# A change to a kernel

A Trainium2 kernel in raw Bass. Each change is traced through the code before it is run; then its result is given, and at the end why.

## The inputs

From the reference program:

~~~python
kernel_name = 'mk_metaformer_d2_conv_nhwc128_1ede7b'
~~~

The reference program's inputs, by name, type and shape:

~~~text
x: float32 [1, 256, 256, 128]
L0_conv_w_q: float32 [128, 128]
L0_conv_w_k: float32 [128, 128]
L0_conv_w_v: float32 [128, 128]
L0_conv_w_o: float32 [128, 128]
L0_conv_w_bias: float32 [128, 4]
L0_ffn_W: float32 [128, 128]
L0_ffn_V: float32 [128, 128]
L0_ffn_gamma: float32 [128]
L0_ffn_beta: float32 [128]
L1_conv_in_w: float32 [512, 128]
L1_conv_conv_w: float32 [256, 4]
L1_conv_conv_b: float32 [256]
L1_conv_x_w: float32 [40, 256]
L1_conv_dt_w: float32 [256, 8]
L1_conv_dt_b: float32 [256]
L1_conv_A_log: float32 [256, 16]
L1_conv_D: float32 [256]
L1_conv_out_w: float32 [128, 256]
L1_ffn_W: float32 [128, 128]
L1_ffn_V: float32 [128, 128]
L1_ffn_gamma: float32 [128]
L1_ffn_beta: float32 [128]
~~~

## The kernel

This version passes the check below. Parts that the changes do not touch are left out, as marked.

~~~python
import concourse.bass as bass
from concourse import mybir
from contextlib import ExitStack
fp32 = mybir.dt.float32
bf16 = mybir.dt.bfloat16
i32 = mybir.dt.int32
ACT = mybir.ActivationFunctionType
ALU = mybir.AluOpType
AX = mybir.AxisListType
NT = 65536
CH = 512
DH = 32
NS = 16
class Queues:
    def __init__(self, nc, ctx, slots):
        self.nc = nc
        self.eng = {"pe": nc.tensor, "act": nc.scalar, "dve": nc.vector, "pool": nc.gpsimd, "sp": nc.sync}
        names = ["pe", "act", "dve", "pool"] + slots
        self.sem = {n: ctx.enter_context(nc.semaphore("s_" + n)) for n in names}
        nums = [s.num for s in self.sem.values()]
        assert nums == list(range(nums[0], nums[0] + len(nums)))
        self.range = range(nums[0], nums[-1] + 1)
        self.count = {n: 0 for n in names}
        self.seen = {e: {} for e in self.eng}
        self.buf = {}
    def w(self, e, *toks):
        for tok in toks:
            if tok is None:
                continue
            if isinstance(tok, list):
                self.w(e, *tok)
                continue
            n, v = tok
            if self.seen[e].get(n, 0) < v:
                self.eng[e].wait_ge(self.sem[n], v)
                self.seen[e][n] = v
    def t(self, e, ins):
        self.count[e] += 1
        ins.then_inc(self.sem[e], 1)
        return (e, self.count[e])
    def dma(self, slot, out, in_, e="sp"):
        self.count[slot] += 16
        self.eng[e].dma_start(out, in_).then_inc(self.sem[slot], 16)
        return (slot, self.count[slot])
    def take(self, name):
        toks = self.buf.get(name)
        assert toks != "busy", name
        self.buf[name] = "busy"
        return toks
    def free(self, name, *toks):
        self.buf[name] = list(toks)
    def settle(self):
        for n, v in self.count.items():
            if v:
                self.w("pool", (n, v))
        self.nc.all_engine_barrier(sem_only=True)
        self.nc.gpsimd.sem_clear(self.range)
        self.nc.all_engine_barrier(sem_only=True)
        self.count = {n: 0 for n in self.count}
        self.seen = {e: {} for e in self.eng}
        self.buf = {k: (v if v == "busy" else None) for k, v in self.buf.items()}
def peeled(nc, n, body):
    body(0, True, False)
    with nc.Fori(1, n - 1) as i:
        body(i, False, False)
    body(n - 1, False, True)
def step(gens, k=1):
    for g in gens:
        for _ in range(k):
            next(g, None)
def finish(g):
    for _ in g:
        pass
def program(nc, a, phases=(0, 1, 2, 3, 4, 5)):
    with ExitStack() as root:
        def sbr(name, shape, dt=fp32):
            return root.enter_context(nc.sbuf_tensor(name, shape, dt))
        slots = ["ld0", "ld1", "le0", "le1", "lf0", "lf1", "st0", "st1", "su0", "su1", "sv0", "sv1", "c0"]
        q = Queues(nc, root, slots)
        w, t, take, free = q.w, q.t, q.take, q.free
        pe, act, dve, pool = nc.tensor, nc.scalar, nc.vector, nc.gpsimd
        ID = sbr("ID", [128, 128])
        CM = sbr("CM", [128, 128])
        JM = sbr("JM", [128, 128])
        EPS = sbr("EPS", [128, 2])
        STATS = sbr("STATS", [128, 128, 6])
        BN = sbr("BN", [128, 8])
        VEC = sbr("VEC", [128, 4])
# ... lines 89 to 94 left out
        q.settle()
        def layernorm(X, ready, psA, psB, sq, rs, out, eps, outfree=()):
            w("pe", ready, take(psA[0]))
            ta = t("pe", pe.matmul(psA[1][:, :], CM[:, :], X, start=True, stop=True))
# ... lines 99 to 128 left out
        def phase0(ctx):
            def sb(name, shape, dt=fp32):
                return ctx.enter_context(nc.sbuf_tensor(name, shape, dt))
            act.preload_act_table_set("natural_log_exp_and_others")
            WB = sb("WB", [128, 4])
            q.dma("c0", WB[:, :], a["w_bias"])
            XR = [sb(f"XR{k}", [128, 4, 128]) for k in range(2)]
            XT = [sb(f"XT{k}", [128, CH]) for k in range(2)]
            XH = [sb(f"XH{k}", [128, CH]) for k in range(2)]
            SQ = [sb(f"SQ{k}", [128, CH]) for k in range(2)]
            RS = [sb(f"RS{k}", [128, CH]) for k in range(2)]
            BS = [sb(f"BS{k}", [4, CH]) for k in range(2)]
            PS = [ctx.enter_context(nc.psum_tensor(f"P0_{k}", [128, CH], fp32)) for k in range(8)]
            q.settle()
            def chunk(off, p):
                w("sp", take(f"XR{p}"))
                tl = q.dma(f"ld{p}", XR[p][:, :, :], a["x"][bass.ds(off, CH), :].rearrange("(g p) c -> p g c", p=128))
# ... lines 146 to 174 left out
            U = 8
# ... lines 176 to 185 left out
        def phase1(ctx):
            def sb(name, shape, dt=fp32):
                return ctx.enter_context(nc.sbuf_tensor(name, shape, dt))
            act.preload_act_table_set("natural_log_exp_and_others")
            WQ, WK, WV, WO, FW = (sb(n, [128, 128]) for n in ("WQ", "WK", "WV", "WO", "FW0"))
            for tile, name in ((WQ, "w_q"), (WK, "w_k"), (WV, "w_v"), (WO, "w_o"), (FW, "L0_WT")):
                q.dma("c0", tile[:, :], a[name])
            NB = sb("NB", [128, 2, 4, 256])
# ... lines 194 to 199 left out
            QT = [sb(f"QT{k}", [128, CH]) for k in range(2)]
            KT = [sb(f"KT{k}", [128, CH]) for k in range(2)]
            VS = [sb(f"VS{k}", [128, 4, 128]) for k in range(2)]
            SS = [sb(f"SS{k}", [128, 2, 256]) for k in range(3)]
            PP = [sb(f"PP{k}", [128, 2, 256]) for k in range(3)]
            MN = [sb(f"MN{k}", [128, 8]) for k in range(3)]
            PT = [sb(f"PT{k}", [128, CH]) for k in range(2)]
            AT = sb("AT", [128, CH])
            T0 = [sb(f"T0{k}", [128, CH]) for k in range(2)]
            SQ = sb("ASQ", [128, CH])
            RS = sb("ARS", [128, CH])
            UU = sb("AUU", [128, CH])
            WX = [sb(f"AWX{k}", [128, CH]) for k in range(2)]
            PS = [ctx.enter_context(nc.psum_tensor(f"P1_{k}", [128, CH], fp32)) for k in range(8)]
            psS, psT, psO, psF, psG = PS[0:3], PS[3:5], PS[5], PS[6], PS[7]
            q.settle()
            ready = {}
            def front(off, p):
                w("sp", take(f"XH{p}"))
                tl = q.dma(f"ld{p}", XHt[p][:, :], a["xhT"][:, bass.ds(off, CH)])
                yield
                w("pe", tl, take("psF"))
                tm = t("pe", pe.matmul(psF[:, :], WQ[:, :], XHt[p][:, :], start=True, stop=True))
                w("act", tm, take(f"QT{p}"))
                tq = t("act", act.activation(QT[p][:, :], psF[:, :], ACT.Copy, scale=-(DH ** -0.5)))
                free("psF", tq)
                yield
                w("pe", take("psF"))
                tm = t("pe", pe.matmul(psF[:, :], WK[:, :], XHt[p][:, :], start=True, stop=True))
                w("dve", tm, take(f"KT{p}"))
                tk = t("dve", dve.tensor_copy(KT[p][:, :], psF[:, :]))
                free("psF", tk)
                yield
                w("pe", take("psF"))
                for g in range(4):
                    tm = t("pe", pe.matmul(psF[:, 128 * g:128 * g + 128], XHt[p][:, 128 * g:128 * g + 128], WV[:, :],
                                           start=True, stop=True))
                free(f"XH{p}", tm)
                w("dve", tm, take(f"VS{p}"))
                tv = t("dve", dve.tensor_copy(VS[p][:, :, :].rearrange("p g c -> p (g c)"), psF[:, :]))
                free("psF", tv)
                ready["QKV", p] = [tq, tk, tv]
                w("sp", take(f"XT{p}"))
                ready["XT", p] = q.dma(f"le{p}", XTt[p][:, :], a["xT"][:, bass.ds(off, CH)])
                yield
            def tail(idx, off, p):
                w("dve", ready["O", p], take("AT"))
                ta = t("dve", dve.tensor_copy(AT[:, :], psO[:, :]))
                free("psO", ta)
                yield
                w("pe", ta, take("psG"))
                tm = t("pe", pe.matmul(psG[:, :], WO[:, :], AT[:, :], start=True, stop=True))
                free("AT", tm)
                w("dve", tm, ready["XT", p], take(f"T0{p}"))
                tx = t("dve", dve.tensor_tensor(out=T0[p][:, :], in0=psG[:, :], in1=XTt[p][:, :], op=ALU.add))
                free("psG", tx)
                free(f"XT{p}", tx)
                w("sp", tx)
                ts = q.dma(f"st{p}", a["t0T"][:, bass.ds(off, CH)], T0[p][:, :])
                yield
                of = take("UU")
                for tu in layernorm(T0[p][:, :], tx, ("psG", psG), ("psF", psF), ("SQ", SQ), ("RS", RS),
                                    UU[:, :], 1, [of]):
                    yield
                free(f"T0{p}", ts, tu)
                w("pe", tu, take("psG"))
                tm = t("pe", pe.matmul(psG[:, :], FW[:, :], UU[:, :], start=True, stop=True))
                free("UU", tm)
                w("act", tm, take(f"WX{p}"))
                tw = t("act", act.activation(WX[p][:, :], psG[:, :], ACT.Copy))
                free("psG", tw)
                yield
                w("dve", tw, take(f"STG{p}"))
                tb = t("dve", dve.bn_stats(STG[p][:, 0:6], WX[p][:, :]))
                w("sp", tw)
                ts = q.dma(f"su{p}", a["wx"][:, bass.ds(off, CH)], WX[p][:, :])
                free(f"WX{p}", ts, tb)
                w("sp", tb)
                ts = q.dma(f"sv{p}", a["stats"][:, bass.ds(idx * 6, 6)], STG[p][:, 0:6])
                free(f"STG{p}", ts)
                yield
            STG = [sb(f"STG{k}", [128, 8]) for k in range(2)]
# ... lines 282 to 319 left out
            def unit_c(u, p):
# ... lines 321 to 330 left out
                return tm
            def pair(p, side):
                for v in range(8 + 4):
                    if v < 8:
# ... lines 335 to 346 left out
            for n in ("QT0", "KT0", "VS0", "XT0"):
                q.buf[n] = "busy"
            def body(i, first, last):
                base = i * (2 * CH)
                ready.clear()
                ready["QKV", 0] = None
                ready["XT", 0] = None
                ready["XT", 1] = None
                ready["O", 1] = None
                side = [front(base + CH, 1)]
                if not first:
                    side.append(tail(i * 2 - 1, base - CH, 1))
                pair(0, side)
                for g in side:
                    finish(g)
                side = [tail(i * 2, base, 0)]
                if not last:
                    side.append(front(base + 2 * CH, 0))
                pair(1, side)
                for g in side:
                    finish(g)
                if last:
                    finish(tail(i * 2 + 1, base + CH, 1))
                q.settle()
            peeled(nc, NT // CH // 2, body)
        def load_stats():
            q.dma("c0", STATS[:, :, :].rearrange("p n s -> p (n s)"), a["stats"])
            q.settle()
        def phase2(ctx):
            def sb(name, shape, dt=fp32):
                return ctx.enter_context(nc.sbuf_tensor(name, shape, dt))
            load_stats()
            bn_final(0, 1)
            NCH, SL = 128, 128
            WV_ = NCH * SL
            VT = sb("VT0", [128, 128])
            Z = sb("Z", [128, WV_])
            Y = sb("Y", [128, WV_])
            ST = sb("ST", [128, NCH])
            DF = sb("DF", [128, NCH])
            DM = sb("DM", [128, 4])
            CAR = sb("CAR", [128, 1])
            FL = sb("FL", [128, 1], i32)
            TP = [sb(f"TP{k}", [128, 2048]) for k in range(2)]
            PS = [ctx.enter_context(nc.psum_tensor(f"P2_{k}", [128, NCH], fp32)) for k in range(3)]
# ... lines 392 to 397 left out
            with nc.Fori(0, NT // WV_) as i:
# ... lines 399 to 446 left out
                for k in range(8):
# ... lines 448 to 453 left out
                    fr[k % 2] = q.dma(f"st{k % 2}", a["x1T"][:, bass.ds(i * WV_ + 2048 * k, 2048)], TP[k % 2][:, :])
                q.settle()
        def mamba(ctx, back):
            def sb(name, shape, dt=fp32):
                return ctx.enter_context(nc.sbuf_tensor(name, shape, dt))
            tag = "b" if back else "f"
            IW = sb(tag + "IW", [128, 4, 128])
            WC = sb(tag + "WC", [128, 2, 4, 128])
            CWB = sb(tag + "CW", [128, 2, 8])
            XB = sb(tag + "XB", [128, 2, 128])
            DTW = sb(tag + "DTW", [128, 2, 128])
            AN = sb(tag + "AN", [128, 2, NS])
            OW = sb(tag + "OW", [128, 2, 128])
            SEL = sb(tag + "SEL", [128, 32, 128], bf16)
            SE = sb(tag + "SE", [128, 32])
            FW = sb(tag + "FW", [128, 128])
            NR = sb(tag + "NR", [128, 2, 128])
            PS = [ctx.enter_context(nc.psum_tensor(f"P{tag}_{k}", [128, CH], fp32)) for k in range(8)]
            psB, psC, psY, psM = PS[0:2], PS[2:3], PS[3:5], PS[5:8]
            q.dma("c0", IW[:, :, :], a["in_wT"].rearrange("c (g d) -> c g d", g=4))
            q.dma("c0", CWB[:, :, 0:4], a["conv_w"].rearrange("(g p) k -> p g k", g=2))
            for j, name in ((4, "conv_b"), (5, "dt_b"), (6, "Dv")):
                for g in range(2):
                    q.dma("c0", CWB[:, g, j:j + 1], a[name][128 * g:128 * g + 128, :])
            q.dma("c0", XB[:, :, :], a["xbc"].rearrange("(g p) n -> p g n", g=2))
            q.dma("c0", DTW[32:40, :, :], a["dt_wT"].rearrange("r (g d) -> r g d", g=2))
            q.dma("c0", AN[:, :, :], a["A_log"].rearrange("(g p) n -> p g n", g=2))
            q.dma("c0", OW[:, :, :], a["out_wT"].rearrange("(g p) n -> p g n", g=2))
            q.dma("c0", SE[:, :], a["sel"])
            q.dma("c0", NR[:, :, :], a["in_w"][0:256, :].rearrange("(g d) c -> d g c", g=2))
            q.dma("c0", FW[:, :], a["L1_WT"])
            act.preload_act_table_set("natural_log_exp_and_others")
            q.settle()
            ta = t("act", act.activation(AN[:, :, :], AN[:, :, :], ACT.Exp))
            w("dve", ta)
            t("dve", dve.tensor_scalar(AN[:, :, :], AN[:, :, :], -1.0, None, ALU.mult))
            t("dve", dve.tensor_copy(SEL[:, :, :], SE[:, :].rearrange("p (s o) -> p s o", o=1).to_broadcast([128, 32, 128])))
            TW = [sb(f"{tag}TW{k}", [128, 128]) for k in range(2)]
            fr, fp = [None, None], [None, None]
            for g in range(2):
                for k in range(4):
                    n = k % 2
                    w("dve", fr[n])
                    tk = t("dve", dve.tensor_scalar(TW[n][:, :], NR[:, g, :], CWB[:, g, k:k + 1], None, ALU.mult))
                    w("pe", tk, fp[n])
                    fr[n] = t("pe", pe.transpose(psM[n][:, 0:128], TW[n][:, :], ID[:, :]))
                    w("act", fr[n])
                    fp[n] = t("act", act.activation(WC[:, g, k, :], psM[n][:, 0:128], ACT.Copy))
            X1 = [sb(f"{tag}X1{k}", [128, CH]) for k in range(2)]
            XH = [sb(f"{tag}XH{k}", [128, CH + 3]) for k in range(2)]
            SQ = sb(tag + "SQ", [128, CH])
            RS = sb(tag + "RS", [128, CH])
            XC = [sb(f"{tag}XC{k}", [128, 2, CH]) for k in range(2)]
            ZG = [sb(f"{tag}ZG{k}", [128, 2, CH]) for k in range(2)]
            LB = [sb(f"{tag}LB{k}", [128, CH], bf16) for k in range(2)]
            R1 = sb(tag + "R1", [128, CH])
            D8 = sb(tag + "D8", [128, CH])
            V1 = sb(tag + "V1", [128, CH])
            V2 = sb(tag + "V2", [128, CH])
            V3 = sb(tag + "V3", [128, CH])
            DT = [sb(f"{tag}DT{k}", [128, 2, CH]) for k in range(2)]
            UT = [sb(f"{tag}UT{k}", [128, 2, CH]) for k in range(2)]
            H = sb(tag + "H", [128, NS, 2, CH])
            DA = [sb(f"{tag}DA{k}", [128, CH]) for k in range(4)]
            NDA = 4
            DB = [sb(f"{tag}DB{k}", [128, CH]) for k in range(3)]
            CS = [sb(f"{tag}CS{k}", [128, CH]) for k in range(3)]
            NHC = 6
            HC = [sb(f"{tag}HC{k}", [128, CH]) for k in range(NHC)]
            G1 = sb(tag + "G1", [128, 2, CH])
            G2 = sb(tag + "G2", [128, 2, CH])
            OU = [sb(f"{tag}OU{k}", [128, CH]) for k in range(2)]
            OF = [sb(f"{tag}OF{k}", [128, CH]) for k in range(2)]
            WX = [sb(f"{tag}WX{k}", [128, CH]) for k in range(2)]
            STG = [sb(f"{tag}STG{k}", [128, 8]) for k in range(2)]
            t("pool", pool.memset(H[:, :, :, :], 0.0))
            t("dve", dve.memset(XH[0][:, :], 0.0))
            t("dve", dve.memset(XH[1][:, :], 0.0))
            q.settle()
            rv = slice(None, None, -1) if back else slice(None)
            last_col = 0 if back else CH - 1
            ready = {}
            def ln1(X, ready_x, m, bank, cen, sq, rs, out, eps):
                w("pe", ready_x, take(m))
                ta = t("pe", pe.matmul(bank[:, :], CM[:, :], X, start=True, stop=True))
                yield None
                w("act", ta)
                tb = t("act", act.activation(sq[:, :], bank[:, :], ACT.Square))
                tc = t("act", act.activation(cen[:, :], bank[:, :], ACT.Copy))
                free(m, tc)
                yield None
                w("pe", tc, take(m))
                td = t("pe", pe.matmul(bank[:, :], JM[:, :], sq[:, :], start=True, stop=True))
                yield None
                w("act", td)
                te = t("act", act.activation(rs[:, :], bank[:, :], ACT.Ln, bias=EPS[:, eps:eps + 1]))
                free(m, te)
                w("act", te)
                tf = t("act", act.activation(rs[:, :], rs[:, :], ACT.Exp, scale=-0.5))
                yield None
                w("dve", tf)
                yield t("dve", dve.tensor_tensor(out=out, in0=cen[:, :], in1=rs[:, :], op=ALU.mult))
            def front(off, p):
                for _ in range(6 if back else 0):
                    yield
                w("sp", take(f"X1{p}"))
                tl = q.dma(f"ld{p}", X1[p][:, :], a["x1T"][:, bass.ds(off, CH)])
                if back:
                    w("sp", take(f"OF{p}"))
                    ready["OF", p] = q.dma(f"le{p}", OF[p][:, :], a["of"][:, bass.ds(off, CH)])
                for _ in range(4):
                    yield
                body = XH[p][:, 0:CH] if back else XH[p][:, 3:CH + 3]
                w("dve", take(f"XH{p}"))
                w("act", take("SQ"))
                for th in ln1(X1[p][:, :], tl, "M0", psM[0], R1, SQ, RS, body, 0):
                    yield
                free("SQ", th)
                o = XH[1 - p]
                if back:
                    tk = t("dve", dve.tensor_copy(XH[p][:, CH:CH + 3], o[:, 0:3]))
                else:
                    tk = t("dve", dve.tensor_copy(XH[p][:, 0:3], o[:, CH:CH + 3]))
                ready["X1", p] = tl
                if not back:
                    free(f"X1{p}", th)
                yield
                tms = []
                for g in range(2):
                    w("pe", tk, take(f"M{g}"))
                    for k in range(4):
                        s0 = 3 - k if back else k
                        tm = t("pe", pe.matmul(psM[g][:, :], WC[:, g, k, :], XH[p][:, s0:s0 + CH], start=(k == 0),
                                               stop=(k == 3)))
                        yield
                    tms.append(tm)
                w("act", take(f"XC{p}"))
                for g in range(2):
                    w("act", tms[g])
                    tx = t("act", act.activation(XC[p][:, g, :], psM[g][:, :], ACT.Silu, bias=CWB[:, g, 4:5]))
                    free(f"M{g}", tx)
                act.preload_act_table_set("natural_log_exp_and_others")
                yield
                tms = []
                for g in range(2):
                    w("pe", take(f"M{g}"))
                    tms.append(t("pe", pe.matmul(psM[g][:, :], IW[:, 2 + g, :], body, start=True, stop=True)))
                free(f"XH{p}", tms[1], tk)
                yield
                yield
                w("act", take(f"ZG{p}"))
                for g in range(2):
                    w("act", tms[g])
                    tg = t("act", act.activation(ZG[p][:, g, :], psM[g][:, :], ACT.Silu))
                    free(f"M{g}", tg)
                act.preload_act_table_set("natural_log_exp_and_others")
                yield
                w("pe", tx, take("M0"))
                for g in range(2):
                    tm = t("pe", pe.matmul(psM[0][:, :], XB[:, g, :], XC[p][:, g, :], start=(g == 0), stop=(g == 1)))
                yield
                w("act", tm, take(f"LB{p}"), take("D8"))
                tb = t("act", act.activation(LB[p][:, :], psM[0][:, :], ACT.Copy))
                td8 = t("act", act.activation(D8[32:40, :], psM[0][32:40, :], ACT.Copy))
                yield
                w("dve", tb, td8)
                tr = t("dve", dve.tensor_tensor(out=R1[64:128, :], in0=psM[0][64:128, :], in1=LB[p][64:128, :], op=ALU.subtract))
                free("M0", tr)
                w("dve", tr)
                tb = t("dve", dve.tensor_copy(LB[p][64:128, :], R1[64:128, :]))
                w("dve", tb)
                tr = t("dve", dve.tensor_tensor(out=R1[96:128, :], in0=R1[96:128, :], in1=LB[p][96:128, :], op=ALU.subtract))
                w("dve", tr)
                ready["LB", p] = t("dve", dve.tensor_copy(LB[p][96:128, :], R1[96:128, :]))
                tms = []
                for g in range(2):
                    w("pe", td8, take(f"M{g}"))
                    tms.append(t("pe", pe.matmul(psM[g][:, :], DTW[32:40, g, :], D8[32:40, :], start=True, stop=True)))
                free("D8", tms[1])
                yield
                yield
                tfree = [take(f"DT{p}"), take(f"UT{p}")]
                for g in range(2):
                    b = CWB[:, g, 5:6]
                    w("act", tms[g], take("V1"), take("V2"), take("V3"))
                    tv = t("act", act.activation(V1[:, :], psM[g][:, :], ACT.Identity, bias=b))
                    ta = t("act", act.activation(V2[:, :], psM[g][:, :], ACT.Abs, bias=b))
                    free(f"M{g}", ta)
                    w("act", ta)
                    te = t("act", act.activation(V2[:, :], V2[:, :], ACT.Exp, scale=-1.0))
                    w("act", te)
                    tn = t("act", act.activation(V3[:, :], V2[:, :], ACT.Ln, bias=1.0))
                    yield
                    w("dve", tv, tn)
                    t1 = t("dve", dve.scalar_tensor_tensor(V1[:, :], V1[:, :], 0.0, V3[:, :], ALU.max, ALU.add))
                    w("dve", te, t1)
                    t2 = t("dve", dve.tensor_scalar(V3[:, :], V2[:, :], 1.0, -1.0, ALU.add, ALU.add))
                    yield
                    w("pool", t2)
                    t3 = t("pool", pool.tensor_tensor(out=V2[:, :], in0=V2[:, :], in1=V3[:, :], op=ALU.subtract))
                    free("V3", t3)
                    w("pool", t3, t1, *tfree)
                    t4 = t("pool", pool.tensor_tensor(out=DT[p][:, g, :], in0=V1[:, :], in1=V2[:, :], op=ALU.add))
                    free("V1", t4)
                    free("V2", t4)
                    yield
                    yield
                    w("dve", t4, *tfree)
                    t5 = t("dve", dve.tensor_tensor(out=UT[p][:, g, :], in0=DT[p][:, g, :], in1=XC[p][:, g, :], op=ALU.mult))
                ready["DT", p] = [t4, t5]
            def main(p, side):
                w("pe", ready["LB", p])
                late = []
                def gather():
                    s, g, tp = late.pop(0)
                    if s == 0:
                        w("pe", take(f"Y{g}"))
                    w("pe", tp)
                    k = (2 * s + g) % NHC
                    ty = t("pe", pe.matmul(psY[g][:, :], ID[:, :], HC[k][:, :], start=(s == 0), stop=(s == NS - 1)))
                    free(f"HC{k}", ty)
                    return ty
                tb, tc, td = {}, {}, {}
                def spread(s):
                    w("pe", take(f"B{s % 2}"))
                    tb[s] = t("pe", pe.matmul(psB[s % 2][:, :], SEL[:, s, :], LB[p][:, :], start=True, stop=True))
                    w("pe", take("C"))
                    tc[s] = t("pe", pe.matmul(psC[0][:, :], SEL[:, NS + s, :], LB[p][:, :], start=True, stop=True))
                def drive(n):
                    s, g = n // 2, n % 2
                    w("dve", tb[s], take(f"DB{n % 3}"), ready["DT", p])
                    td[n] = t("dve", dve.tensor_tensor(out=DB[n % 3][:, :], in0=UT[p][:, g, :], in1=psB[s % 2][:, :], op=ALU.mult))
                    if g == 1:
                        free(f"B{s % 2}", td[n])
                spread(0)
                drive(0)
                for s in range(NS):
                    for g in range(2):
                        n = 2 * s + g
                        w("act", ready["DT", p], take(f"DA{n % NDA}"))
                        ta = t("act", act.activation(DA[n % NDA][:, :], DT[p][:, g, :], ACT.Exp, scale=AN[:, g, s:s + 1]))
                        if g == 0:
                            w("act", tc[s], take(f"CS{s % 3}"))
                            tcs = t("act", act.activation(CS[s % 3][:, :], psC[0][:, :], ACT.Copy))
                            free("C", tcs)
                            if s + 1 < NS:
                                spread(s + 1)
                        if n + 1 < 2 * NS:
                            drive(n + 1)
                        w("dve", td[n], ta, take(f"H{n}"))
                        th = t("dve", dve.tensor_tensor_scan(H[:, s, g, rv], DA[n % NDA][:, rv], DB[n % 3][:, rv],
                                                             H[:, s, g, last_col:last_col + 1], ALU.mult, ALU.add))
                        free(f"DA{n % NDA}", th)
                        free(f"DB{n % 3}", th)
                        w("pool", th, tcs, take(f"HC{n % NHC}"))
                        tp = t("pool", pool.tensor_tensor(out=HC[n % NHC][:, :], in0=H[:, s, g, :], in1=CS[s % 3][:, :], op=ALU.mult))
                        free(f"H{n}", tp)
                        late.append((s, g, tp))
                        if len(late) >= NHC - 1:
                            gather()
                        if g == 1:
                            free(f"CS{s % 3}", tp)
                        step(side)
                free(f"DT{p}", ta)
                free(f"UT{p}", td[2 * NS - 1])
                free(f"LB{p}", tc[NS - 1])
                while late:
                    ready["Y"] = gather()
            def tail(idx, off, p):
                w("pool", take("G2"))
                w("dve", ready["Y"], take("G1"))
                for g in range(2):
                    tg = t("dve", dve.scalar_tensor_tensor(G1[:, g, :], XC[p][:, g, :], CWB[:, g, 6:7], psY[g][:, :],
                                                           ALU.mult, ALU.add))
                    free(f"Y{g}", tg)
                    w("pool", tg)
                    th = t("pool", pool.tensor_tensor(out=G2[:, g, :], in0=G1[:, g, :], in1=ZG[p][:, g, :], op=ALU.mult))
                free(f"XC{p}", tg)
                free(f"ZG{p}", th)
                free("G1", th)
                yield
                yield
                yield
                w("pe", th, take("M2"))
                for g in range(2):
                    tm = t("pe", pe.matmul(psM[2][:, :], OW[:, g, :], G2[:, g, :], start=(g == 0), stop=(g == 1)))
                free("G2", tm)
                yield
                yield
                if not back:
                    w("act", tm, take(f"OU{p}"))
                    to = t("act", act.activation(OU[p][:, :], psM[2][:, :], ACT.Copy))
                    free("M2", to)
                    w("sp", to)
                    ts = q.dma(f"st{p}", a["of"][:, bass.ds(off, CH)], OU[p][:, :])
                    free(f"OU{p}", ts)
                    yield
                    return
                w("pool", ready["OF", p], ready["X1", p])
                tp = t("pool", pool.tensor_tensor(out=OF[p][:, :], in0=OF[p][:, :], in1=X1[p][:, :], op=ALU.add))
                w("dve", tm, tp, take(f"OU{p}"))
                to = t("dve", dve.tensor_tensor(out=OU[p][:, :], in0=psM[2][:, :], in1=OF[p][:, :], op=ALU.add))
                free("M2", to)
                free(f"OF{p}", to)
                free(f"X1{p}", tp)
                w("sp", to)
                ts = q.dma(f"st{p}", a["t1T"][:, bass.ds(off, CH)], OU[p][:, :])
                yield
                w("dve", take("UU"))
                for tu in ln1(OU[p][:, :], to, "M2", psM[2], V7, V4, V5, V6[:, :], 1):
                    yield
                free(f"OU{p}", ts, tu)
                yield
                w("pe", tu, take("M2"))
                tm = t("pe", pe.matmul(psM[2][:, :], FW[:, :], V6[:, :], start=True, stop=True))
                free("UU", tm)
                yield
                w("act", tm, take(f"WX{p}"))
                tw = t("act", act.activation(WX[p][:, :], psM[2][:, :], ACT.Copy))
                free("M2", tw)
                yield
                w("dve", tw, take(f"STG{p}"))
                tb = t("dve", dve.bn_stats(STG[p][:, 0:6], WX[p][:, :]))
                w("sp", tw)
                ts = q.dma(f"su{p}", a["wx"][:, bass.ds(off, CH)], WX[p][:, :])
                free(f"WX{p}", ts, tb)
                w("sp", tb)
                ts = q.dma(f"sv{p}", a["stats"][:, bass.ds(idx * 6, 6)], STG[p][:, 0:6])
                free(f"STG{p}", ts)
                yield
            if back:
                V4, V5, V6, V7 = (sb(n, [128, CH]) for n in ("V4", "V5", "V6", "V7"))
            NCK = NT // CH
            pos = (lambda c: NCK - 1 - c) if back else (lambda c: c)
            finish(front(pos(0) * CH, 0))
            q.settle()
            U = 4
            def body(i, first, last):
                ready.clear()
                for n in ("DT", "LB", "OF", "X1"):
                    ready[n, 0] = ready[n, 1] = None
                ready["Y"] = None
                for k in range(U):
                    at = lambda j: pos(U * i + k + j)
                    side = []
                    if not (first and k == 0):
                        side.append(tail(at(-1), at(-1) * CH, (k + 1) % 2))
                        next(side[0])
                    if not (last and k == U - 1):
                        side.append(front(at(1) * CH, (k + 1) % 2))
                    main(k % 2, side)
                    for g in side:
                        finish(g)
                if last:
                    finish(tail(pos(NCK - 1), pos(NCK - 1) * CH, 1))
                q.settle()
            peeled(nc, NCK // U, body)
        def phase5(ctx):
            def sb(name, shape, dt=fp32):
                return ctx.enter_context(nc.sbuf_tensor(name, shape, dt))
            load_stats()
            bn_final(2, 3)
            VT = sb("VT1", [128, 128])
            Z = [sb(f"RZ{k}", [128, CH]) for k in range(2)]
            T1 = [sb(f"RT{k}", [128, CH]) for k in range(2)]
            YB = [sb(f"RY{k}", [128, CH]) for k in range(2)]
            OT = [sb(f"RO{k}", [128, 4, 128]) for k in range(2)]
            PC = [ctx.enter_context(nc.psum_tensor(f"P5_{k}", [128, CH], fp32)) for k in range(2)]
            PO = ctx.enter_context(nc.psum_tensor("P5_o", [128, CH], fp32))
            PW = ctx.enter_context(nc.psum_tensor("P5_w", [128, CH], fp32))
            WM = sb("WM", [128, CH], bf16)
# ... lines 825 to 828 left out
            ready = {}
            def fill(off, p):
                w("sp", take(f"Z{p}"), take(f"T{p}"))
                tl = q.dma(f"ld{p}", Z[p][:, :], a["wx"][:, bass.ds(off, CH)])
                ready["T", p] = q.dma(f"le{p}", T1[p][:, :], a["t1T"][:, bass.ds(off, CH)])
                w("dve", tl)
                tz = t("dve", dve.tensor_scalar(Z[p][:, :], Z[p][:, :], BN[:, 2:3], BN[:, 3:4], ALU.mult, ALU.add))
                yield
                w("pe", tz, take(f"PC{p}"))
                tm = t("pe", pe.matmul(PC[p][:, :], ID[:, :], Z[p][:, :], start=True, stop=True))
                free(f"Z{p}", tm)
                yield
            def emit(off, p):
                w("dve", ready["T", p], ready["Y", p])
                ta = t("dve", dve.tensor_tensor(out=T1[p][:, :], in0=T1[p][:, :], in1=YB[p][:, :], op=ALU.add))
# ... lines 844 to 875 left out
            q.settle()
            def body(i, first, last):
                base = i * (2 * CH)
                ready.clear()
                ready["T", 0] = ready["T", 1] = ready["Y", 1] = None
                none = iter(())
                chain(0, none if first else emit(base - CH, 1), fill(base + CH, 1))
                q.w("pe", ready["Y", 0])
                chain(1, emit(base, 0), none if last else fill(base + 2 * CH, 0))
                if last:
                    finish(emit(base + CH, 1))
                q.settle()
            peeled(nc, NT // CH // 2, body)
        FILL, FILLS = 432, 2
# ... lines 890 to 893 left out
def scratch(nc, a):
    for name, shape in (("xT", (128, NT)), ("xhT", (128, NT)), ("biasD", (4, NT)), ("t0T", (128, NT)), ("wx", (128, NT)),
                        ("x1T", (128, NT)), ("of", (128, NT)), ("t1T", (128, NT)), ("stats", (128, 768))):
        if name not in a:
            a[name] = nc.dram_tensor("scr_" + name, shape, fp32).ap()
# ... lines 899 to 922 left out
def kernel(**inputs):
# ... lines 924 to 927 left out
    a = {n: nc.dram_tensor("in_" + n, x.shape, mybir.dt.from_np(x.dtype), kind="ExternalInput").ap()
         for n, x in arrays.items()}
    a["out"] = nc.dram_tensor("out_y", (NT, 128), fp32, kind="ExternalOutput").ap()
# ... lines 931 to 935 left out
~~~

## The check

Each version is built for the chip and then run in the instruction-level simulator with its race detector on. The run must end, and the outputs must be finite and agree with the reference within bounds. A version can fail by a data race, a semaphore race, a deadlock, NaN or inf, wrong values, a read of memory that it has not written, or a refusal by the build. The simulator fills memory that was never written with NaN and refuses most reads of bytes that still belong to an earlier tile.

## Change 1, to the kernel above

~~~diff
--- before.py
+++ after.py
@@ -467,7 +467,8 @@
             SEL = sb(tag + "SEL", [128, 32, 128], bf16)
             SE = sb(tag + "SE", [128, 32])
             FW = sb(tag + "FW", [128, 128])
-            NR = sb(tag + "NR", [128, 2, 128])
+            XC = [sb(f"{tag}XC{k}", [128, 2, CH]) for k in range(4)]
+            NR = XC[0][:, :, 0:128]
             PS = [ctx.enter_context(nc.psum_tensor(f"P{tag}_{k}", [128, CH], fp32)) for k in range(8)]
             psB, psC, psY, psM = PS[0:2], PS[2:3], PS[3:5], PS[5:8]
             q.dma("c0", IW[:, :, :], a["in_wT"].rearrange("c (g d) -> c g d", g=4))
@@ -488,7 +489,7 @@
             w("dve", ta)
             t("dve", dve.tensor_scalar(AN[:, :, :], AN[:, :, :], -1.0, None, ALU.mult))
             t("dve", dve.tensor_copy(SEL[:, :, :], SE[:, :].rearrange("p (s o) -> p s o", o=1).to_broadcast([128, 32, 128])))
-            TW = [sb(f"{tag}TW{k}", [128, 128]) for k in range(2)]
+            TW = [XC[1][:, k, 0:128] for k in range(2)]
             fr, fp = [None, None], [None, None]
             for g in range(2):
                 for k in range(4):
@@ -499,33 +500,29 @@
                     fr[n] = t("pe", pe.transpose(psM[n][:, 0:128], TW[n][:, :], ID[:, :]))
                     w("act", fr[n])
                     fp[n] = t("act", act.activation(WC[:, g, k, :], psM[n][:, 0:128], ACT.Copy))
+            q.settle()
             X1 = [sb(f"{tag}X1{k}", [128, CH]) for k in range(2)]
             XH = [sb(f"{tag}XH{k}", [128, CH + 3]) for k in range(2)]
             SQ = sb(tag + "SQ", [128, CH])
-            RS = sb(tag + "RS", [128, CH])
-            XC = [sb(f"{tag}XC{k}", [128, 2, CH]) for k in range(2)]
-            ZG = [sb(f"{tag}ZG{k}", [128, 2, CH]) for k in range(2)]
+            ZG = [sb(f"{tag}ZG{k}", [128, 2, CH]) for k in range(4)]
+            CEN = sb(tag + "CEN", [128, CH])
             LB = [sb(f"{tag}LB{k}", [128, CH], bf16) for k in range(2)]
             R1 = sb(tag + "R1", [128, CH])
-            D8 = sb(tag + "D8", [128, CH])
+            D8 = R1
             V1 = sb(tag + "V1", [128, CH])
             V2 = sb(tag + "V2", [128, CH])
             V3 = sb(tag + "V3", [128, CH])
             DT = [sb(f"{tag}DT{k}", [128, 2, CH]) for k in range(2)]
             UT = [sb(f"{tag}UT{k}", [128, 2, CH]) for k in range(2)]
             H = sb(tag + "H", [128, NS, 2, CH])
-            DA = [sb(f"{tag}DA{k}", [128, CH]) for k in range(4)]
-            NDA = 4
+            DA = [sb(f"{tag}DA{k}", [128, CH]) for k in range(3)]
+            NDA = 3
             DB = [sb(f"{tag}DB{k}", [128, CH]) for k in range(3)]
             CS = [sb(f"{tag}CS{k}", [128, CH]) for k in range(3)]
-            NHC = 6
+            NHC = 5
             HC = [sb(f"{tag}HC{k}", [128, CH]) for k in range(NHC)]
             G1 = sb(tag + "G1", [128, 2, CH])
-            G2 = sb(tag + "G2", [128, 2, CH])
             OU = [sb(f"{tag}OU{k}", [128, CH]) for k in range(2)]
-            OF = [sb(f"{tag}OF{k}", [128, CH]) for k in range(2)]
-            WX = [sb(f"{tag}WX{k}", [128, CH]) for k in range(2)]
-            STG = [sb(f"{tag}STG{k}", [128, 8]) for k in range(2)]
             t("pool", pool.memset(H[:, :, :, :], 0.0))
             t("dve", dve.memset(XH[0][:, :], 0.0))
             t("dve", dve.memset(XH[1][:, :], 0.0))
@@ -538,7 +535,7 @@
                 ta = t("pe", pe.matmul(bank[:, :], CM[:, :], X, start=True, stop=True))
                 yield None
                 w("act", ta)
-                tb = t("act", act.activation(sq[:, :], bank[:, :], ACT.Square))
+                t("act", act.activation(sq[:, :], bank[:, :], ACT.Square))
                 tc = t("act", act.activation(cen[:, :], bank[:, :], ACT.Copy))
                 free(m, tc)
                 yield None
@@ -553,31 +550,23 @@
                 yield None
                 w("dve", tf)
                 yield t("dve", dve.tensor_tensor(out=out, in0=cen[:, :], in1=rs[:, :], op=ALU.mult))
-            def front(off, p):
-                for _ in range(6 if back else 0):
-                    yield
+            def front(off, p, r):
                 w("sp", take(f"X1{p}"))
                 tl = q.dma(f"ld{p}", X1[p][:, :], a["x1T"][:, bass.ds(off, CH)])
-                if back:
-                    w("sp", take(f"OF{p}"))
-                    ready["OF", p] = q.dma(f"le{p}", OF[p][:, :], a["of"][:, bass.ds(off, CH)])
-                for _ in range(4):
-                    yield
+                yield
+                yield
                 body = XH[p][:, 0:CH] if back else XH[p][:, 3:CH + 3]
                 w("dve", take(f"XH{p}"))
                 w("act", take("SQ"))
-                for th in ln1(X1[p][:, :], tl, "M0", psM[0], R1, SQ, RS, body, 0):
+                for th in ln1(X1[p][:, :], tl, "M0", psM[0], CEN, SQ, SQ, body, 0):
                     yield
                 free("SQ", th)
+                free(f"X1{p}", th)
                 o = XH[1 - p]
                 if back:
                     tk = t("dve", dve.tensor_copy(XH[p][:, CH:CH + 3], o[:, 0:3]))
                 else:
                     tk = t("dve", dve.tensor_copy(XH[p][:, 0:3], o[:, CH:CH + 3]))
-                ready["X1", p] = tl
-                if not back:
-                    free(f"X1{p}", th)
-                yield
                 tms = []
                 for g in range(2):
                     w("pe", tk, take(f"M{g}"))
@@ -586,11 +575,13 @@
                         tm = t("pe", pe.matmul(psM[g][:, :], WC[:, g, k, :], XH[p][:, s0:s0 + CH], start=(k == 0),
                                                stop=(k == 3)))
                         yield
+                        if k % 2:
+                            yield
                     tms.append(tm)
-                w("act", take(f"XC{p}"))
+                w("act", take(f"XC{r}"))
                 for g in range(2):
                     w("act", tms[g])
-                    tx = t("act", act.activation(XC[p][:, g, :], psM[g][:, :], ACT.Silu, bias=CWB[:, g, 4:5]))
+                    tx = t("act", act.activation(XC[r][:, g, :], psM[g][:, :], ACT.Silu, bias=CWB[:, g, 4:5]))
                     free(f"M{g}", tx)
                 act.preload_act_table_set("natural_log_exp_and_others")
                 yield
@@ -598,47 +589,57 @@
                 for g in range(2):
                     w("pe", take(f"M{g}"))
                     tms.append(t("pe", pe.matmul(psM[g][:, :], IW[:, 2 + g, :], body, start=True, stop=True)))
+                    yield
                 free(f"XH{p}", tms[1], tk)
                 yield
                 yield
-                w("act", take(f"ZG{p}"))
+                w("act", take(f"ZG{r}"))
                 for g in range(2):
                     w("act", tms[g])
-                    tg = t("act", act.activation(ZG[p][:, g, :], psM[g][:, :], ACT.Silu))
+                    tg = t("act", act.activation(ZG[r][:, g, :], psM[g][:, :], ACT.Silu))
                     free(f"M{g}", tg)
                 act.preload_act_table_set("natural_log_exp_and_others")
-                yield
-                w("pe", tx, take("M0"))
+                ready["XC", r] = tx
+                yield
+            def second(off, p, r):
+                for _ in range(17 if back else 8):
+                    yield
+                if back:
+                    w("sp", take(f"OF{p}"))
+                    tq = q.dma(f"le{p}", OF[p][:, :], a["of"][:, bass.ds(off, CH)])
+                    ready["OF", p] = [tq, q.dma(f"lf{p}", X1R[p][:, :], a["x1T"][:, bass.ds(off, CH)])]
+                w("pe", ready["XC", r], take("M2"))
                 for g in range(2):
-                    tm = t("pe", pe.matmul(psM[0][:, :], XB[:, g, :], XC[p][:, g, :], start=(g == 0), stop=(g == 1)))
+                    tm = t("pe", pe.matmul(psM[2][:, :], XB[:, g, :], XC[r][:, g, :], start=(g == 0), stop=(g == 1)))
+                    if g == 0:
+                        yield
                 yield
                 w("act", tm, take(f"LB{p}"), take("D8"))
-                tb = t("act", act.activation(LB[p][:, :], psM[0][:, :], ACT.Copy))
-                td8 = t("act", act.activation(D8[32:40, :], psM[0][32:40, :], ACT.Copy))
+                tb = t("act", act.activation(LB[p][:, :], psM[2][:, :], ACT.Copy))
+                td8 = t("act", act.activation(D8[32:40, :], psM[2][32:40, :], ACT.Copy))
                 yield
                 w("dve", tb, td8)
-                tr = t("dve", dve.tensor_tensor(out=R1[64:128, :], in0=psM[0][64:128, :], in1=LB[p][64:128, :], op=ALU.subtract))
-                free("M0", tr)
+                tr = t("dve", dve.tensor_tensor(out=R1[64:128, :], in0=psM[2][64:128, :], in1=LB[p][64:128, :], op=ALU.subtract))
+                free("M2", tr)
                 w("dve", tr)
                 tb = t("dve", dve.tensor_copy(LB[p][64:128, :], R1[64:128, :]))
                 w("dve", tb)
                 tr = t("dve", dve.tensor_tensor(out=R1[96:128, :], in0=R1[96:128, :], in1=LB[p][96:128, :], op=ALU.subtract))
                 w("dve", tr)
                 ready["LB", p] = t("dve", dve.tensor_copy(LB[p][96:128, :], R1[96:128, :]))
-                tms = []
-                for g in range(2):
-                    w("pe", td8, take(f"M{g}"))
-                    tms.append(t("pe", pe.matmul(psM[g][:, :], DTW[32:40, g, :], D8[32:40, :], start=True, stop=True)))
-                free("D8", tms[1])
-                yield
                 yield
                 tfree = [take(f"DT{p}"), take(f"UT{p}")]
                 for g in range(2):
                     b = CWB[:, g, 5:6]
-                    w("act", tms[g], take("V1"), take("V2"), take("V3"))
-                    tv = t("act", act.activation(V1[:, :], psM[g][:, :], ACT.Identity, bias=b))
-                    ta = t("act", act.activation(V2[:, :], psM[g][:, :], ACT.Abs, bias=b))
-                    free(f"M{g}", ta)
+                    w("pe", td8, take("M2"))
+                    tm = t("pe", pe.matmul(psM[2][:, :], DTW[32:40, g, :], D8[32:40, :], start=True, stop=True))
+                    if g:
+                        free("D8", tm)
+                    yield
+                    w("act", tm, take("V1"), take("V2"), take("V3"))
+                    tv = t("act", act.activation(V1[:, :], psM[2][:, :], ACT.Identity, bias=b))
+                    ta = t("act", act.activation(V2[:, :], psM[2][:, :], ACT.Abs, bias=b))
+                    free("M2", ta)
                     w("act", ta)
                     te = t("act", act.activation(V2[:, :], V2[:, :], ACT.Exp, scale=-1.0))
                     w("act", te)
@@ -648,7 +649,6 @@
                     t1 = t("dve", dve.scalar_tensor_tensor(V1[:, :], V1[:, :], 0.0, V3[:, :], ALU.max, ALU.add))
                     w("dve", te, t1)
                     t2 = t("dve", dve.tensor_scalar(V3[:, :], V2[:, :], 1.0, -1.0, ALU.add, ALU.add))
-                    yield
                     w("pool", t2)
                     t3 = t("pool", pool.tensor_tensor(out=V2[:, :], in0=V2[:, :], in1=V3[:, :], op=ALU.subtract))
                     free("V3", t3)
@@ -657,9 +657,8 @@
                     free("V1", t4)
                     free("V2", t4)
                     yield
-                    yield
                     w("dve", t4, *tfree)
-                    t5 = t("dve", dve.tensor_tensor(out=UT[p][:, g, :], in0=DT[p][:, g, :], in1=XC[p][:, g, :], op=ALU.mult))
+                    t5 = t("dve", dve.tensor_tensor(out=UT[p][:, g, :], in0=DT[p][:, g, :], in1=XC[r][:, g, :], op=ALU.mult))
                 ready["DT", p] = [t4, t5]
             def main(p, side):
                 w("pe", ready["LB", p])
@@ -719,25 +718,23 @@
                 free(f"LB{p}", tc[NS - 1])
                 while late:
                     ready["Y"] = gather()
-            def tail(idx, off, p):
-                w("pool", take("G2"))
+            def tail(idx, off, p, r):
                 w("dve", ready["Y"], take("G1"))
                 for g in range(2):
-                    tg = t("dve", dve.scalar_tensor_tensor(G1[:, g, :], XC[p][:, g, :], CWB[:, g, 6:7], psY[g][:, :],
+                    tg = t("dve", dve.scalar_tensor_tensor(G1[:, g, :], XC[r][:, g, :], CWB[:, g, 6:7], psY[g][:, :],
                                                            ALU.mult, ALU.add))
                     free(f"Y{g}", tg)
                     w("pool", tg)
-                    th = t("pool", pool.tensor_tensor(out=G2[:, g, :], in0=G1[:, g, :], in1=ZG[p][:, g, :], op=ALU.mult))
-                free(f"XC{p}", tg)
-                free(f"ZG{p}", th)
-                free("G1", th)
+                    th = t("pool", pool.tensor_tensor(out=G1[:, g, :], in0=G1[:, g, :], in1=ZG[r][:, g, :], op=ALU.mult))
+                free(f"XC{r}", tg)
+                free(f"ZG{r}", th)
                 yield
                 yield
                 yield
                 w("pe", th, take("M2"))
                 for g in range(2):
-                    tm = t("pe", pe.matmul(psM[2][:, :], OW[:, g, :], G2[:, g, :], start=(g == 0), stop=(g == 1)))
-                free("G2", tm)
+                    tm = t("pe", pe.matmul(psM[2][:, :], OW[:, g, :], G1[:, g, :], start=(g == 0), stop=(g == 1)))
+                free("G1", tm)
                 yield
                 yield
                 if not back:
@@ -749,63 +746,73 @@
                     free(f"OU{p}", ts)
                     yield
                     return
-                w("pool", ready["OF", p], ready["X1", p])
-                tp = t("pool", pool.tensor_tensor(out=OF[p][:, :], in0=OF[p][:, :], in1=X1[p][:, :], op=ALU.add))
+                w("pool", ready["OF", p])
+                tp = t("pool", pool.tensor_tensor(out=OF[p][:, :], in0=OF[p][:, :], in1=X1R[p][:, :], op=ALU.add))
                 w("dve", tm, tp, take(f"OU{p}"))
                 to = t("dve", dve.tensor_tensor(out=OU[p][:, :], in0=psM[2][:, :], in1=OF[p][:, :], op=ALU.add))
                 free("M2", to)
                 free(f"OF{p}", to)
-                free(f"X1{p}", tp)
                 w("sp", to)
                 ts = q.dma(f"st{p}", a["t1T"][:, bass.ds(off, CH)], OU[p][:, :])
                 yield
-                w("dve", take("UU"))
-                for tu in ln1(OU[p][:, :], to, "M2", psM[2], V7, V4, V5, V6[:, :], 1):
+                w("act", take("UU"))
+                for tu in ln1(OU[p][:, :], to, "M2", psM[2], V7, V4, V4, V7[:, :], 1):
                     yield
                 free(f"OU{p}", ts, tu)
                 yield
                 w("pe", tu, take("M2"))
-                tm = t("pe", pe.matmul(psM[2][:, :], FW[:, :], V6[:, :], start=True, stop=True))
+                tm = t("pe", pe.matmul(psM[2][:, :], FW[:, :], V7[:, :], start=True, stop=True))
                 free("UU", tm)
                 yield
-                w("act", tm, take(f"WX{p}"))
-                tw = t("act", act.activation(WX[p][:, :], psM[2][:, :], ACT.Copy))
+                w("act", tm, take("WX"))
+                tw = t("act", act.activation(WX[:, :], psM[2][:, :], ACT.Copy))
                 free("M2", tw)
                 yield
                 w("dve", tw, take(f"STG{p}"))
-                tb = t("dve", dve.bn_stats(STG[p][:, 0:6], WX[p][:, :]))
+                tb = t("dve", dve.bn_stats(STG[p][:, 0:6], WX[:, :]))
                 w("sp", tw)
-                ts = q.dma(f"su{p}", a["wx"][:, bass.ds(off, CH)], WX[p][:, :])
-                free(f"WX{p}", ts, tb)
+                ts = q.dma(f"su{p}", a["wx"][:, bass.ds(off, CH)], WX[:, :])
+                free("WX", ts, tb)
                 w("sp", tb)
                 ts = q.dma(f"sv{p}", a["stats"][:, bass.ds(idx * 6, 6)], STG[p][:, 0:6])
                 free(f"STG{p}", ts)
                 yield
             if back:
-                V4, V5, V6, V7 = (sb(n, [128, CH]) for n in ("V4", "V5", "V6", "V7"))
+                X1R = [sb(f"X1R{k}", [128, CH]) for k in range(2)]
+                V4, V7 = (sb(n, [128, CH]) for n in ("V4", "V7"))
+                OF = [sb(f"{tag}OF{k}", [128, CH]) for k in range(2)]
+                WX = sb(tag + "WX", [128, CH])
+                STG = [sb(f"{tag}STG{k}", [128, 8]) for k in range(2)]
             NCK = NT // CH
             pos = (lambda c: NCK - 1 - c) if back else (lambda c: c)
-            finish(front(pos(0) * CH, 0))
+            finish(front(pos(0) * CH, 0, 0))
+            finish(second(pos(0) * CH, 0, 0))
+            q.settle()
+            finish(front(pos(1) * CH, 1, 1))
             q.settle()
             U = 4
             def body(i, first, last):
                 ready.clear()
-                for n in ("DT", "LB", "OF", "X1"):
+                for n in ("DT", "LB", "OF"):
                     ready[n, 0] = ready[n, 1] = None
+                for r in range(4):
+                    ready["XC", r] = None
                 ready["Y"] = None
                 for k in range(U):
-                    at = lambda j: pos(U * i + k + j)
+                    at = lambda j: pos(U * i + k + j) * CH
                     side = []
                     if not (first and k == 0):
-                        side.append(tail(at(-1), at(-1) * CH, (k + 1) % 2))
+                        side.append(tail(pos(U * i + k - 1), at(-1), (k + 1) % 2, (k + 3) % 4))
                         next(side[0])
                     if not (last and k == U - 1):
-                        side.append(front(at(1) * CH, (k + 1) % 2))
+                        side.append(second(at(1), (k + 1) % 2, (k + 1) % 4))
+                    if not (last and k >= U - 2):
+                        side.append(front(at(2), k % 2, (k + 2) % 4))
                     main(k % 2, side)
                     for g in side:
                         finish(g)
                 if last:
-                    finish(tail(pos(NCK - 1), pos(NCK - 1) * CH, 1))
+                    finish(tail(pos(NCK - 1), pos(NCK - 1) * CH, 1, 3))
                 q.settle()
             peeled(nc, NCK // U, body)
         def phase5(ctx):
~~~

### Trace

1. The hunks, in order.
   - Setup: `NR` becomes `XC[0][:, :, 0:128]` and `TW` becomes slices of `XC[1]`. `XC` grows to 4 buffers. A `q.settle()` is added after the `WC` loop.
   - Buffers: `RS`, `G2`, `V5`, `V6` and one `WX` go. `ZG` grows to 4 and `CEN` is new. `D8 = R1`, `NDA = 3`, `NHC = 5`. `OF`, `WX`, `STG` and the new `X1R` exist only when `back`.
   - `ln1`: the Square token is no longer named. Both callers pass one buffer as `sq` and `rs`.
   - `front` is split into `front(off, p, r)` on banks M0/M1 and `second(off, p, r)` on M2.
   - `tail`: `G1` is multiplied in place, `X1R` replaces `X1`, and `V7` is normalised in place.
   - Driver: the prelude runs front 0, second 0, front 1. Each main runs tail(c-1), second(c+1) and front(c+2).

2. Setup aliases. The DMA into `NR` is followed by `q.settle()`, so the `tensor_scalar` reads written bytes. `TW[n]` is written after `w("dve", fr[n])`, as its earlier reader requires. Can a late read of `TW` meet the first Silu write into `XC[1]`? No: the new `q.settle()` waits for every count and puts barriers between. `NR` and `TW` are distinct `XC` tensors.

3. Space, per partition, back direction.
   - Root names shown: 3·512 + 8 + 3072 + 32 + 16 = 4664.
   - Weights: 2048 + 4096 + 64 + 1024 + 1024 + 128 + 1024 + 8192 + 128 + 512 = 18240.
   - Working: XC 16384, ZG 16384, X1 4096, XH 4120, SQ 2048, CEN 2048, LB 2048, R1+V1+V2+V3 8192, DT 8192, UT 8192, H 65536, DA 6144, DB 6144, CS 6144, HC 10240, G1 4096, OU 4096, X1R 4096, V4+V7 4096, OF 4096, WX 2048, STG 64 = 188504.
   - Total 211408. The Trainium skill gives about 208 KiB, so about 1584 remain. Rounding adds some 80 bytes. The version before totals 209360, so growth is 2048. Root lines 89 to 94 are unseen, so a small doubt stays.

4. M2 is taken by both `tail` and `second`, and `take` asserts that the name is not busy. Do they overlap? One `next` on tail comes before main.
   - Forward tail: step 3 takes M2 and step 5 frees it.
   - Back tail: taken 3, freed 5; taken 6, freed 7; taken 8, freed 9; taken 12, freed 13.
   - Forward second: 8 yields, so step 9 takes M2, step 10 ends the sum, 11 copies, 12 frees. Step 13 takes and 14 frees; 16 takes and 17 frees; it ends at 19.
   - Back second: 17 yields, so the same pattern starts at 18 and ends at 28.
   Main makes 32 steps, so no overlap and no busy assertion. The accumulation split by a yield at 9/10 has no other writer in its bank.

5. `front` on M0/M1: ln1 takes M0 at step 3, frees at 4, takes at 5, frees at 6, and gives `th` at 7. Step 8 writes `tk` and takes M0 for four matmuls. Step 14 takes M1. Step 20 frees both. Steps 21 and 22 take them again; step 25 runs Silu, and the generator ends at 26. No other generator uses M0 or M1.

6. Ring of four for `XC`/`ZG`. Body k: tail uses r=(k+3)%4, second (k+1)%4, front (k+2)%4.
   - First body, k=0: XC0 and XC1 are busy from the prelude; front takes XC2. k=1: tail frees r0, front takes r3. k=2: front takes r0, tail frees r1. k=3: front takes r1, tail frees r2.
   - At the loop edge, 0, 1 and 3 are busy and 2 is free. The middle body starts and ends in that state.
   - Last body: fronts at k=0, 1 reach chunks 126 and 127; seconds at k=0..2 reach 127; the last tail uses p=1, r=3, chunk 127.
   Could Silu overwrite an `XC[r]` still read? `free(f"XC{r}", tg)` is the last reader. The earlier PE and `t5` reads precede it through `tb`, `ready["LB"]` and `ready["DT"]`.

7. `D8 = R1`. ScalarE writes partitions 32:40, VectorE only 64:128, and the matmul reads 32:40. `free("D8", tm)` at g=1 guards the rewrite. Does the next `tr` meet the last copy out of `R1[96:128]`? Both are VectorE, and `w("dve", te, t1)` waits for a later VectorE count than that copy. That closes it. `front` no longer touches `R1`.

8. `ln1` with `sq` = `rs`. The PE waits `tc`, a later ScalarE count than Square, so Square is covered. `te` overwrites SQ only after `w("act", td)`. For the next chunk, is CEN guarded without a name of its own? `w("act", take("SQ"))` waits `th`, which read both CEN and SQ. In tail, `w("act", take("UU"))` waits `tm`, the FW matmul, which itself waited `tu`; so V4 and V7 are both released. The in-place output waits `tf`, and V7's old value is used only there.

9. `second` arithmetic. M2 is reused after `tr`, which waited `tb` and `td8`, so all readers are done. For g=1 it waits `ta`, the second ScalarE read. V1 and V2 are freed after the pool add, V3 after the pool subtract. `t4` waits `*tfree`: the last Exp and the last `td`, and `td` is later than the old `t5` read of DT. `t5` reads `XC[r]`, ordered after Silu through `ready["XC", r]`, `td8` and the chain to `t4`. LB has `take(f"LB{p}")`, the last SEL matmul. Each Silu group is followed at once by the table preload, with no yield inside.

10. `XH` history. front(c+2, p) reads `XH[1-p]`, chunk c+1, written in the previous main or the prelude. Chunk 0 reads the zeros in XH[1], and chunk 1 then reads XH[0]. The PE waits `tk`, a VectorE count above `th`. X1 is freed by `th`, which follows the PE read.

11. `OF` and `X1R`. second at step 18 takes OF{p}; tail with the same p frees it at step 5. Is `X1R` unguarded? Its reader is `tp`, and `free(f"OF{p}", to)` gives a token that waited `tp`. The two loads use `le{p}` and `lf{p}`, which are separate semaphores, and the pool waits the full count of both. The `None` at a body start is covered by `q.settle()`.

12. `G1` in place: the pool waits `tg` for each g; the PE waits `th`; `free("G1", tm)` holds the next VectorE write. `WX` is freed by its DMA and `bn_stats`.

13. `NHC = 5`: gather starts when `late` holds 4, so at n=3 it frees HC0 and at n=4 HC1; n=5 takes HC0, free. Y0 is first taken at n=3, after tail freed it before main. `NDA = 3`: each DA is freed by its own scan.

14. Every wait names an instruction issued earlier, so no cycle can form. No failure was found. The riskiest access is the `R1`/`D8` sharing with M2 shared by tail and second; `w("dve", tb, td8)` and the 8/17 yields close it. The remaining doubt is the roughly 1584 bytes of space. Forecast: the version passes.

Verdict before the run: it passes the check (chance of passing: 88 in 100).

### Result

The version passed the check.

## Why change 1 passed

A near version was refused by the build:

~~~text
AssertionError: ran out of SBUF while allocating tensor bWX0 (dt.float32[128, 512]); need 2048B, have 1408B (base=227936, top=229344)
  line 899, in program: f(ctx)
  line 896, in <lambda>: for n, f in enumerate((phase0, phase1, phase2, lambda c: mamba(c, False), lambda c: mamba(c, True), phase5)):
  line 783, in mamba: WX = [sb(f"{tag}WX{k}", [128, CH]) for k in range(2)]
  line 458, in sb: return ctx.enter_context(nc.sbuf_tensor(name, shape, dt))
~~~

From that version to this one:

~~~diff
--- before.py
+++ after.py
@@ -468,5 +468,6 @@
             SE = sb(tag + "SE", [128, 32])
             FW = sb(tag + "FW", [128, 128])
-            NR = sb(tag + "NR", [128, 2, 128])
+            XC = [sb(f"{tag}XC{k}", [128, 2, CH]) for k in range(4)]
+            NR = XC[0][:, :, 0:128]
             PS = [ctx.enter_context(nc.psum_tensor(f"P{tag}_{k}", [128, CH], fp32)) for k in range(8)]
             psB, psC, psY, psM = PS[0:2], PS[2:3], PS[3:5], PS[5:8]
@@ -489,5 +490,5 @@
             t("dve", dve.tensor_scalar(AN[:, :, :], AN[:, :, :], -1.0, None, ALU.mult))
             t("dve", dve.tensor_copy(SEL[:, :, :], SE[:, :].rearrange("p (s o) -> p s o", o=1).to_broadcast([128, 32, 128])))
-            TW = [sb(f"{tag}TW{k}", [128, 128]) for k in range(2)]
+            TW = [XC[1][:, k, 0:128] for k in range(2)]
             fr, fp = [None, None], [None, None]
             for g in range(2):
@@ -500,8 +501,8 @@
                     w("act", fr[n])
                     fp[n] = t("act", act.activation(WC[:, g, k, :], psM[n][:, 0:128], ACT.Copy))
+            q.settle()
             X1 = [sb(f"{tag}X1{k}", [128, CH]) for k in range(2)]
             XH = [sb(f"{tag}XH{k}", [128, CH + 3]) for k in range(2)]
             SQ = sb(tag + "SQ", [128, CH])
-            XC = [sb(f"{tag}XC{k}", [128, 2, CH]) for k in range(4)]
             ZG = [sb(f"{tag}ZG{k}", [128, 2, CH]) for k in range(4)]
             CEN = sb(tag + "CEN", [128, CH])
@@ -602,10 +603,10 @@
                 yield
             def second(off, p, r):
+                for _ in range(17 if back else 8):
+                    yield
                 if back:
                     w("sp", take(f"OF{p}"))
                     tq = q.dma(f"le{p}", OF[p][:, :], a["of"][:, bass.ds(off, CH)])
                     ready["OF", p] = [tq, q.dma(f"lf{p}", X1R[p][:, :], a["x1T"][:, bass.ds(off, CH)])]
-                for _ in range(17 if back else 8):
-                    yield
                 w("pe", ready["XC", r], take("M2"))
                 for g in range(2):
@@ -764,13 +765,13 @@
                 free("UU", tm)
                 yield
-                w("act", tm, take(f"WX{p}"))
-                tw = t("act", act.activation(WX[p][:, :], psM[2][:, :], ACT.Copy))
+                w("act", tm, take("WX"))
+                tw = t("act", act.activation(WX[:, :], psM[2][:, :], ACT.Copy))
                 free("M2", tw)
                 yield
                 w("dve", tw, take(f"STG{p}"))
-                tb = t("dve", dve.bn_stats(STG[p][:, 0:6], WX[p][:, :]))
+                tb = t("dve", dve.bn_stats(STG[p][:, 0:6], WX[:, :]))
                 w("sp", tw)
-                ts = q.dma(f"su{p}", a["wx"][:, bass.ds(off, CH)], WX[p][:, :])
-                free(f"WX{p}", ts, tb)
+                ts = q.dma(f"su{p}", a["wx"][:, bass.ds(off, CH)], WX[:, :])
+                free("WX", ts, tb)
                 w("sp", tb)
                 ts = q.dma(f"sv{p}", a["stats"][:, bass.ds(idx * 6, 6)], STG[p][:, 0:6])
@@ -781,5 +782,5 @@
                 V4, V7 = (sb(n, [128, CH]) for n in ("V4", "V7"))
                 OF = [sb(f"{tag}OF{k}", [128, CH]) for k in range(2)]
-                WX = [sb(f"{tag}WX{k}", [128, CH]) for k in range(2)]
+                WX = sb(tag + "WX", [128, CH])
                 STG = [sb(f"{tag}STG{k}", [128, 8]) for k in range(2)]
             NCK = NT // CH
~~~

SBUF space in the backward pass is the tightest point. The near version stopped at `bWX0`: "need 2048B, have 1408B (base=227936, top=229344)". From there it still needed two `WX` of 2048 and two `STG` of 32, 4160 bytes, so it was 2752 short.

This version lays `NR` over `XC[0]` (1024 saved) and `TW` over `XC[1]` (1024), and keeps one `WX` (2048). That is 4096 bytes, which leaves 1408 + 4096 - 4160 = 1344. The deciding rule is the allocator's top, which comes from the message. The aliases are safe in time: setup ends in `q.settle()` before any Silu writes `XC`. The single `WX` is held by `take("WX")` and `free("WX", ts, tb)`.

The moved yields in `second` matter too. With `take(f"OF{p}")` ahead of them, main step 1 of the second chunk would take `OF0`, which the prelude's `second` took and `tail` frees only at step 5; `assert toks != "busy", name` would fire (not run, the space failure came first). Now the take comes at step 18.

On a chip. No chip run of this version is shown, and a pass in the simulator leaves that open.

The trace in hindsight. The forecast was right. Step 3 decided it, with step 11 for `OF`. Recounted: 4664 + 18240 + 188504 = 211408, and the version before gives 209360. The 1584 bytes left by the trace compare with 1344 derived from the message. Step 3 left root lines 89 to 94 open; the pass shows that they and the rounding fit. The M2 steps (3 to 13 in the backward `tail`, 18 to 26 in `second`) recount the same. Step 2 credits the new `q.settle()`, though the one after the memsets also stands before the first Silu.

To carry over. When a change deepens buffer rings in a nearly full SBUF, add up every live tensor in bytes for the fullest phase. For each name taken in a stepped generator, compare its take step with the step at which the other generator frees it.
